# Rescheduling of start-up loads, raw weight-block traffic and the last half-layer magnitude test, with a 128-partition context tile

A Trainium2 kernel in raw Bass, reviewed for correctness before it was run.

## The reference

~~~python
import numpy as np
import jax
import jax.numpy as jnp
def _softmax(x, axis=-1):
    return jax.nn.softmax(x, axis=axis)
def _gelu(x):
    return jax.nn.gelu(x, approximate=True)
def _silu(x):
    return jax.nn.silu(x)
def _sigmoid(x):
    return jax.nn.sigmoid(x)
def _layernorm(x, axis=-1, eps=1e-05):
    m = jnp.mean(x, axis=axis, keepdims=True)
    v = jnp.var(x, axis=axis, keepdims=True)
    return (x - m) / jnp.sqrt(v + eps)
def _scatter_add(tgt, idx, src, axis=0):
    return tgt.at[idx].add(src)
def _segment_sum(src, seg, n):
    return jax.ops.segment_sum(src, seg, n)
kernel_name = 'mk_xattn_ffn_d1_seqx_r4_f8169c'
def setup_inputs(seed: int=0):
    np.random.seed(seed)
    _w = jnp.asarray
    def _rec_inputs():
        import jax
        import jax.numpy as jnp
        _rk = jax.random.key(seed)
        x = -0.000125 + 0.9999 * jax.random.normal(jax.random.fold_in(_rk, 1), (8, 256, 256), jnp.float32)
        _lenS = 256 - jax.random.randint(jax.random.fold_in(_rk, 7), (8,), 0, max(1, 256 // 4) + 1, jnp.int32)
        _lenS2 = 120 - jax.random.randint(jax.random.fold_in(_rk, 8), (8,), 0, max(1, 120 // 4) + 1, jnp.int32)
        _ctx_1024P = jax.random.normal(jax.random.fold_in(_rk, 11), (8, 16, 256), jnp.float32)
        _ctx_1024c = jax.random.dirichlet(jax.random.fold_in(_rk, 511), 0.3 * jnp.ones((16,), jnp.float32), (8, 120))
        _ctx_1024t = jnp.einsum('bsk,bkd->bsd', _ctx_1024c, _ctx_1024P)
        _ctx_1024t = _ctx_1024t * jax.lax.rsqrt(jnp.mean(jnp.square(_ctx_1024t)) + 1e-12) * 0.953939
        ctx_1024 = -1.78809e-06 + 0.0312453 * (_ctx_1024t + 0.3 * jax.random.normal(jax.random.fold_in(_rk, 611), (8, 120, 256), jnp.float32))
        return (x, ctx_1024)
    x, ctx_1024 = _rec_inputs()
    def _L0_xattn_setup():
        import jax, jax.numpy as jnp
        import numpy as np
        E, T, H, F = (16, 512, 256, 1024)
        key = jax.random.key(seed)
        kx, k1, k2, k3 = jax.random.split(key, 4)
        s = 1.0 / np.sqrt(H)
        return {'x': jax.random.normal(kx, (E, T, H), dtype=jnp.float32), 'w1': jax.random.normal(k1, (E, F, H), dtype=jnp.float32) * s, 'v1': jax.random.normal(k2, (E, F, H), dtype=jnp.float32) * s, 'w2': jax.random.normal(k3, (E, F, H), dtype=jnp.float32) * s}
    _L0_xattn_all = _L0_xattn_setup()
    _L0_xattn_in = {k: v for k, v in _L0_xattn_all.items() if k in ()}
    del _L0_xattn_all
    def _L0_ffn_setup():
        import jax, jax.numpy as jnp
        import numpy as np
        D_IN, D_HID = (256, 1024)
        def _ternary(key, shape):
            return jax.random.randint(key, shape, -1, 2).astype(jnp.float32)
        def _tlin(x, w, s):
            return jnp.einsum('bsi,oi->bso', x, w) * s
        key = jax.random.key(seed)
        ks = jax.random.split(key, 12)
        inv = lambda fan: 1.0 / np.sqrt(fan).astype(np.float32)
        return {'x': jax.random.normal(ks[0], (4, 512, D_IN), dtype=jnp.float32), 'w1_w': _ternary(ks[1], (D_HID, D_IN)), 'w1_s': jax.random.uniform(ks[2], (D_HID,), dtype=jnp.float32) * inv(D_IN), 'w2_w': _ternary(ks[3], (D_HID, D_IN)), 'w2_s': jax.random.uniform(ks[4], (D_HID,), dtype=jnp.float32) * inv(D_IN), 'h1_w': _ternary(ks[5], (D_HID, D_HID)), 'h1_s': jax.random.uniform(ks[6], (D_HID,), dtype=jnp.float32) * inv(D_HID), 'h2_w': _ternary(ks[7], (D_HID, D_HID)), 'h2_s': jax.random.uniform(ks[8], (D_HID,), dtype=jnp.float32) * inv(D_HID), 'w3_w': _ternary(ks[9], (D_IN, D_HID)), 'w3_s': jax.random.uniform(ks[10], (D_IN,), dtype=jnp.float32) * inv(D_HID)}
    _L0_ffn_all = _L0_ffn_setup()
    _L0_ffn_in = {k: v for k, v in _L0_ffn_all.items() if k in ('w1_w', 'w1_s', 'w2_w', 'w2_s', 'h1_w', 'h1_s', 'h2_w', 'h2_s', 'w3_w', 'w3_s')}
    del _L0_ffn_all
    return {'x': x, 'ctx_1024': ctx_1024, 'L0_ffn_w1_w': _L0_ffn_in['w1_w'], 'L0_ffn_w1_s': _L0_ffn_in['w1_s'], 'L0_ffn_w2_w': _L0_ffn_in['w2_w'], 'L0_ffn_w2_s': _L0_ffn_in['w2_s'], 'L0_ffn_h1_w': _L0_ffn_in['h1_w'], 'L0_ffn_h1_s': _L0_ffn_in['h1_s'], 'L0_ffn_h2_w': _L0_ffn_in['h2_w'], 'L0_ffn_h2_s': _L0_ffn_in['h2_s'], 'L0_ffn_w3_w': _L0_ffn_in['w3_w'], 'L0_ffn_w3_s': _L0_ffn_in['w3_s']}
def reference(x, ctx_1024, L0_ffn_w1_w, L0_ffn_w1_s, L0_ffn_w2_w, L0_ffn_w2_s, L0_ffn_h1_w, L0_ffn_h1_s, L0_ffn_h2_w, L0_ffn_h2_s, L0_ffn_w3_w, L0_ffn_w3_s):
    import jax
    import jax.numpy as jnp
    def _L0_xattn_ref(x, w1, v1, w2):
        import jax, jax.numpy as jnp
        import numpy as np
        E, T, H, F = (16, 512, 256, 1024)
        x1 = jnp.einsum('eth,efh->etf', x, w1)
        x2 = jnp.einsum('eth,efh->etf', x, v1)
        h = jax.nn.gelu(x1, approximate=True) * x2
        return jnp.einsum('etf,efh->eth', h, w2)
    def _L0_ffn_ref(x, w1_w, w1_s, w2_w, w2_s, h1_w, h1_s, h2_w, h2_s, w3_w, w3_s):
        import jax, jax.numpy as jnp
        import numpy as np
        D_IN, D_HID = (256, 1024)
        def _ternary(key, shape):
            return jax.random.randint(key, shape, -1, 2).astype(jnp.float32)
        def _tlin(x, w, s):
            return jnp.einsum('bsi,oi->bso', x, w) * s
        h = jax.nn.silu(_tlin(x, w1_w, w1_s)) * _tlin(x, w2_w, w2_s)
        h = jax.nn.gelu(_tlin(h, h1_w, h1_s), approximate=False)
        h = jax.nn.gelu(_tlin(h, h2_w, h2_s), approximate=False)
        return _tlin(h, w3_w, w3_s)
    x = x + _L0_xattn_ref(_layernorm(x, axis=-1), ctx_1024, ctx_1024, ctx_1024)
    x = x + _L0_ffn_ref(_layernorm(x, axis=-1), L0_ffn_w1_w, L0_ffn_w1_s, L0_ffn_w2_w, L0_ffn_w2_s, L0_ffn_h1_w, L0_ffn_h1_s, L0_ffn_h2_w, L0_ffn_h2_s, L0_ffn_w3_w, L0_ffn_w3_s)
    return x
_drawn_inputs = setup_inputs
def setup_inputs(seed=0):
    import zlib
    import numpy as np
    out = dict(_drawn_inputs(seed))
    spreads = {}
    factors = {}
    for name, (base, spread) in spreads.items():
        noise = np.random.default_rng([zlib.crc32(name.encode()), seed]).standard_normal(out[name].shape)
        drawn = base * np.exp(spread * noise) if base else spread * noise
        out[name] = jnp.asarray(drawn.astype(out[name].dtype))
    for name, factor in factors.items():
        out[name] = (out[name] * factor).astype(out[name].dtype)
    return out
~~~

## The kernel before

This version passed the check below.

Parts that the change does not touch are left out, as marked.

~~~python
import concourse.bass as bass
from concourse import mybir
from contextlib import ExitStack
NB = 8
TB = 256
D = 256
S = 120
F = 1024
NT = 4
TT = 512
NC = 2
EPS = 1e-5
NP = 7
FRESH = (0, 1, 5)
STORED = {2: 0, 3: 1, 4: 2, 1: 3, 0: 4, 5: 5, 6: 6, "A21": 7}
EIGHT = ((0, 0, 0, 0, (1, 0)), (1, 4, 4, 0, (1, 0)), (2, 0, 0, 0, (0, 0)), (3, 4, 4, 0, (0, 0)),
         (2, 8, 0, 1, (0, 1)), (3, 12, 4, 1, (0, 1)), (4, 8, 0, 1, (1, 1)), (5, 12, 4, 1, (1, 1)))
BANKS8 = ((4, 5, 0, 1), (2, 3, 4, 5), (4, 5, 0, 1), (4, 5, 2, 3))
FILLED = {(0, 0): 0, (0, 1): 16, (0, 2): 44, (1, 0): 60, (1, 1): 88, (1, 2): 116, (2, 0): 132}
ENTRIES = {(0, 0): 0, (0, 1): 6, (0, 2): 13, (1, 0): 14, (1, 1): 21, (1, 2): 28}
RING = 8
WRING = 3
TURN = ((0, 1, 2, 3, 4, 5), (0, 1, 2, 3, 4, 5), (4, 5, 0, 1, 2, 3), (2, 3, 4, 5, 0, 1))
SPIN = (20, 3, 3, 4, 4)
def xattn_ffn(nc, x, ctx_tok, ctx_feat, w1, w2, h1, h2, w3, cols, s3, out):
    f32, f32r, u16, i32 = mybir.dt.float32, mybir.dt.float32r, mybir.dt.uint16, mybir.dt.int32
    bf16 = mybir.dt.bfloat16
    ALU, ACT = mybir.AluOpType, mybir.ActivationFunctionType
    AX = mybir.AxisListType
    ctx = ExitStack()
    with ctx:
        def sb(name, shape, dt, where=ctx):
            return where.enter_context(nc.sbuf_tensor(name, shape, dt))
        def sem(name):
            return ctx.enter_context(nc.semaphore(name))
# ... lines 36 to 44 left out
        with early:
# ... lines 46 to 48 left out
            gx = sb("gx", [128, 2, D], f32, early)
            gct = sb("gct", [S, D], f32, early)
            gcf = sb("gcf", [128, 2, S], f32, early)
            gst = sb("gst", [128, 2, 6], f32, early)
            gmv = sb("gmv", [128, 2, 2], f32, early)
            grs = sb("grs", [128, 2], f32, early)
            gxn = sb("gxn", [128, 2, D], f32, early)
            gxt = sb("gxt", [128, 2, TB], f32, early)
            ggl = sb("ggl", [S, TB], f32, early)
            ghh = sb("ghh", [S, TB], f32, early)
            gX = sb("gX", [128, 2, TB], f32, early)
            gSL = sb("gSL", [128, TB], f32, early)
            gA = sb("gA", [128, 8, TB], f32, early)
            gB = sb("gB", [128, 8, TB], f32, early)
            gy = sb("gy", [128, 2, D], f32, early)
        xs = sb("xs", [128, 16, D], f32)
        H = [sb("H0", [128, 8, 2, TT], f32), sb("H1", [128, 8, 2, TT], f32)]
        early = ExitStack()
        with early:
            stage = [sb(f"stage{i}", [128, F], f32, early) for i in range(4)]
        TR = sb("TR", [128, RING, 2, TT], f32r)
        WR = [sb(f"WR{i}", [128, 4 * 512], f32r) for i in range(WRING)]
        W12 = sb("W12", [128, 2, 2, F], f32r)
        X = sb("X", [128, 2, 2, 2, TT], f32r)
        SL = sb("SL", [128, 2, TT], f32)
        Y = sb("Y", [128, 2, TT], f32)
        ct = sb("ct", [S, 2, 2, D], f32)
        cf = sb("cf", [128, 2, 2, 2, S], f32)
        xn = [sb(f"xn{i}", [128, 2, 2, D], f32) for i in range(2)]
        xt = sb("xt", [128, 2, 2, TB], f32)
        gl = sb("gl", [S, 2, TB], f32)
        hh = sb("hh", [S, 2, TB], f32)
        st = sb("st", [128, 2, 4, 2, 6], f32)
        mv = sb("mv", [128, 2, 4, 2, 2], f32)
        rs = sb("rs", [128, 2, 4, 2], f32)
        wS = {n: nc.dram_tensor(f"blocks_{n}", [NP + 1, 128, 4, 512], f32, kind="Internal").ap() for n in ("h1", "h2")}
        wL = nc.dram_tensor("last_w", [128, 8, D], f32, kind="Internal").ap()
        P = [ctx.enter_context(nc.psum_tensor(f"P{i}", [128, 512], f32)) for i in range(8)]
        s_x0 = [sem("s_in0a"), sem("s_in0b")]
        s_x = [sem(f"s_in{b}") for b in range(NB)]
        s_cf = [sem(f"s_cf{t}") for t in range(NT)]
        s_ct = [sem(f"s_ct{t}") for t in range(NT)]
        s_sc, s_s3 = sem("s_sc"), sem("s_s3")
        s_w12 = [sem(f"s_w12{i}") for i in range(4)]
        s_cp = sem("s_cp")
        s_raw = [sem(f"s_raw{i}") for i in range(8)]
        s_comb = sem("s_comb")
# ... lines 96 to 113 left out
        s_tab, s_ab, s_fl, s_fp, s_ft = sem("s_tab"), sem("s_ab"), sem("s_fl"), sem("s_fp"), sem("s_ft")
        g_w, g_in, g_out = sem("g_w"), sem("g_in"), sem("g_out")
        g_st, g_mv, g_ve, g_rs, g_xn, g_tr = (sem(f"g_{n}") for n in ("st", "mv", "ve", "rs", "xn", "tr"))
        g_xt, g_s, g_gl, g_h, g_o, g_x2 = (sem(f"g_{n}") for n in ("xt", "s", "gl", "h", "o", "x2"))
# ... lines 118 to 153 left out
        GELU = {(0, 1): 0, (1, 1): 4, (0, 0): 8, (1, 0): 12}
# ... lines 155 to 163 left out
        PLAIN = {0: (0, 0), 3: (1, 1), 5: (1, 0)}
        SUMS = {1: ((0, 1), (0, 0), (0, 0), 0), 2: ((1, 1), (0, 0), (0, 0), 4), 6: ((1, 0), (0, 0), (0, 0), 8),
# ... lines 166 to 168 left out
        AREA = ((1, 0, 1), (1, 1, 1), (1, 0, 0), (0, 0, 0), (0, 1, 0), (1, 1, 1), (0, 1, 0), (0, 0, 0))
# ... lines 170 to 180 left out
        ORDER = [("eight", i) for i in range(8)] + [("h", 0, s) for s in (0, 5, 6)]
        ORDER += [("again", i) for i in range(7)] + [("h", 1, 0), ("again", 7), ("h", 1, 5), ("h", 1, 6)]
        TESTS = len(ORDER)
        def tests_by(r):
            if r < 6:
                return ORDER.index(("eight", (0, 1, 4, 5, 6, 7)[r])) + 1
            n = 0
            for c in range(NC):
                for at in (0, 5, 6):
                    if ENTRIES[c, 1] + at <= r:
                        n = ORDER.index(("h", c, at)) + 1
            return n
        block = ctx.enter_context(nc.Block())
        @block.sync
        def _(eng):
            def load_x(b):
                eng.dma_start(xs[:, 2 * b:2 * b + 2, :], x_v[b]).then_inc(s_x[b], 16)
            def load_cf(t):
                if t >= 2:
                    eng.wait_ge(s_s, 2 * (t - 1))
                eng.dma_start(cf[:, t % 2, :, :, :], ctx_feat[:, t, :, :, :]).then_inc(s_cf[t], 16)
            def load_ct(t):
                if t >= 2:
                    eng.wait_ge(s_o, 2 * (t - 1))
                eng.dma_start(ct[:, t % 2, :, :], ctx_tok[:, 2 * t:2 * t + 2, :]).then_inc(s_ct[t], 16)
            def load_raw(q):
                if q in (3, 4):
                    eng.wait_ge(s_lo, 4 * (q - 2))
# ... lines 209 to 211 left out
            def block_out(L, i):
                s, blk = ((0, 0), (5, 1), (6, 3), ("A21", 2))[i]
                eng.dma_start(wS[("h1", "h2")[L]][STORED[s]], (h1, h2)[L][:, :, blk, :]).then_inc(s_blk[L][i], 16)
            def sums_out(q):
                eng.wait_ge(s_comb, 4 * (q + 1))
                dst = wS[("h1", "h2")[layer_of(q)]][0:4, :, q % 4, :].rearrange("s p o -> p s o")
                eng.dma_start(dst, raw(q)).then_inc(s_S[q], 16)
            def load_w8(r):
                i = (3, 2, 0, 1, 3, 2)[r]
                if r >= WRING:
# ... lines 222 to 225 left out
            def load_w(c, L, s):
                r = entry(c, L, s)
                reuse(r - WRING)
                if s in (0, 5, 6):
                    eng.wait_ge(s_blk[L][(0, 5, 6).index(s)], 16)
                else:
                    for q in range(8):
# ... lines 233 to 249 left out
                        eng.wait_ge(s_tf, fill(c, L, r - ENTRIES[c, L], 3) + 1)
                    else:
                        eng.wait_ge(s_tf, FILLED[c + 1, 0])
                eng.wait_ge(s_ab, tests_by(r))
            def load_check(i):
                if i >= 2:
                    eng.wait_ge(s_ab, ORDER.index(("again", i - 2)) + 1)
                else:
                    eng.wait_ge(s_s, 8)
                to = (xn[0], xt)[i % 2][:, :, :, :].rearrange("p a b d -> p (a b d)")
                j = i % 2
                if i < 4:
                    eng.dma_start(to, w12[j][:, i // 2, :]).then_inc(s_chk[j], 16)
                elif i < 6:
                    eng.dma_start(to.rearrange("p (k o) -> p k o", k=2), h2[:, 2 * j:2 * j + 2, 2, :]).then_inc(s_chk[j], 16)
                else:
                    eng.dma_start(to.rearrange("p (k o) -> p k o", k=4), w3[:, 4 * j:4 * j + 4, :]).then_inc(s_chk[j], 16)
            for j in range(2):
                eng.dma_start(xs[:, j, :], x_v[0, :, j, :]).then_inc(s_x0[j], 16)
            load_x(1)
            for i in range(4):
                eng.dma_start(stage[i][:, :], w12[i % 2][:, i // 2, :]).then_inc(s_w12[i], 16)
            load_x(2)
            load_x(3)
            eng.dma_start(sc[:, :], cols).then_inc(s_sc, 16)
            eng.wait_ge(s_w12[3], 16)
            block_out(0, 3)
            load_cf(1)
            load_ct(1)
            block_out(0, 2)
            load_raw(0)
            load_w8(0)
            load_raw(1)
            load_w8(1)
            block_out(0, 0)
            load_x(4)
            load_x(5)
            load_cf(2)
            load_ct(2)
            block_out(0, 1)
            load_w8(2)
            load_raw(2)
            load_x(6)
            load_x(7)
            load_raw(3)
            sums_out(0)
            load_w8(3)
            load_raw(4)
            load_cf(3)
            load_ct(3)
            sums_out(1)
            for i in range(3):
                block_out(1, i)
            eng.dma_start(s3b[:, :], s3.broadcast_to([128, D])).then_inc(s_s3, 16)
            eng.dma_start(wL, w3).then_inc(s_w3, 16)
            sums_out(2)
            load_w8(4)
            load_raw(5)
            sums_out(3)
            load_raw(7)
            sums_out(4)
            load_raw(6)
            load_w8(5)
            load_w(0, 1, 0)
            sums_out(5)
            load_w(0, 1, 1)
            sums_out(6)
            load_w(0, 1, 2)
            sums_out(7)
            for s in range(3, NP):
                load_w(0, 1, s)
            load_w3(0)
            for s in range(3):
                load_w(1, 0, s)
            for q in range(4):
                eng.wait_ge(s_y2, q + 1)
                b = (2, 3, 0, 1)[q]
                eng.dma_start(out_v[b], xs[:, 2 * b:2 * b + 2, :]).then_inc(s_out, 16)
            load_check(0)
            load_check(1)
# ... lines 330 to 336 left out
            for s in range(2, NP):
                load_w(1, 1, s)
            load_w3(1)
            for q in range(2):
                eng.wait_ge(s_y2, 4 + q + 1)
                eng.dma_start(out_v[6 + q], xs[:, 12 + 2 * q:14 + 2 * q, :]).then_inc(s_out, 16)
            for j in range(4):
                eng.wait_ge(s_y2, 6 + j + 1)
                eng.dma_start(out_v[4 + j // 2, :, j % 2, :], xs[:, 8 + j, :]).then_inc(s_out, 16)
            eng.wait_ge(s_ft, 1)
            v = eng.value_load(ft[0:1, 0:1].bitcast(i32))
            with eng.If(v != 0):
                eng.wait_ge(s_out, 16 * (NB + 2))
                for n, w in (("w1", w1), ("w2", w2), ("h1", h1), ("h2", h2), ("w3", w3)):
                    eng.dma_start(gw[n][:], w).then_inc(g_w, 16)
                for b in range(NB):
                    if b:
                        eng.wait_ge(g_out, 16 * b)
                    eng.dma_start(gx[:, :, :], x_v[b]).then_inc(g_in, 16)
                    eng.dma_start(gcf[:, :, :], ctx_feat[:, b // 2, :, b % 2, :]).then_inc(g_in, 16)
                    eng.dma_start(gct[:, :], ctx_tok[:, b, :]).then_inc(g_in, 16)
                    eng.wait_ge(g_y2, b + 1)
                    eng.dma_start(out_v[b], gx[:, :, :]).then_inc(g_out, 16)
                eng.wait_ge(g_out, 16 * NB)
            eng.wait_ge(s_out, 16 * (NB + 2))
        @block.gpsimd
        def _(eng):
            eng.memset(mhalf[:, :], -0.5).then_inc(s_mh, 1)
            eng.memset(ident[:, :], 0.0).then_inc(s_id, 1)
            eng.wait_ge(s_id, 1)
            eng.affine_select(out=ident[:, :], in_=ident[:, :], compare_op=ALU.not_equal, fill=1.0,
                              base=0, pattern=[[-1, 128]], channel_multiplier=1).then_inc(s_id, 1)
            eng.memset(ones[:, :], 1.0).then_inc(s_one, 1)
            eng.wait_ge(s_mh, 1)
            def rstd(norm, b, n):
                eng.wait_ge(s_mv[norm], b + 1)
                eng.tensor_scalar(rs[:, norm, b % 4, :], mv[:, norm, b % 4, :, 1], EPS, None, ALU.add).then_inc(s_ve, 1)
                eng.wait_ge(s_ve, n)
                eng.tensor_tensor(rs[:, norm, b % 4, :], rs[:, norm, b % 4, :], mhalf[:, :], ALU.pow).then_inc(s_rs[norm], 1)
            def rstds(n, *which):
                for norm, b in which:
# ... lines 378 to 392 left out
        def _(eng):
            def magnitude(i, a):
                if i:
                    eng.wait_ge(s_fl, i)
                if i in (0, 4):
                    eng.wait_ge(s_g, 8 + 2 * i)
                if i == ORDER.index(("again", 0)):
                    eng.wait_ge(s_g, 32)
                eng.activation(SL[:, :, :].rearrange("p a t -> p (a t)"), a, ACT.Abs).then_inc(s_ab, 1)
            def test_eight(i):
                r = EIGHT[i][0]
                half = 1 if i in (2, 3, 6, 7) else 0
                weights_in(eng, r)
                magnitude(ORDER.index(("eight", i)), WR[r % WRING][:, F * half:F * (half + 1)].bitcast(f32))
            def test_h(c, s):
                r = entry(c, 1, s)
                weights_in(eng, r)
                magnitude(ORDER.index(("h", c, s)), WR[r % WRING][:, F * c:F * (c + 1)].bitcast(f32))
            def test_again(i):
                eng.wait_ge(s_chk[i % 2], 16 * (i // 2 + 1))
                magnitude(ORDER.index(("again", i)), (xn[0], xt)[i % 2][:, :, :, :].rearrange("p a b d -> p (a b d)"))
            def table(func):
                eng.activation(spare[:, :], mhalf[:, :], func).then_inc(s_tab, 1)
# ... lines 416 to 436 left out
            def silu(t, m):
# ... lines 438 to 443 left out
                if g == 16:
                    eng.wait_ge(s_fl, ORDER.index(("h", 0, 6)) + 1)
                i = 2 * m
                eng.activation(SL[:, g % 2, :], P[TURN[t][i % 6]][:, :], ACT.Silu, scale=sc[:, m:m + 1]).then_inc(s_sl, 1)
# ... lines 448 to 473 left out
            def snap(c, L, s, m):
                to = {0: (0, 0), 1: (1, 0), 2: (0, 1)}[s]
                product_done(eng, c, L, s, m)
                if (c, L) == (0, 1) and s < 2:
                    area_left(eng, 0, to)
                eng.activation(tile(target(c, L), to, m), bank(c, L, s, m)[:, :], ACT.Copy).then_inc(s_sn, 1)
            def gelu(c, L, blk, m):
                col = 16 + 8 * L + 4 * blk[0] + m
                to = tile(target(c, L), blk, m)
                if blk == (1, 0):
                    product_done(eng, c, L, 6, m)
                    src = bank(c, L, 6, m)[:, :]
                else:
                    eng.wait_ge(s_cd, 12 * layer_no(c, L) + GELU[blk] + m + 1)
                    src = to
                eng.activation(to, src, ACT.Gelu, scale=sc[:, col:col + 1]).then_inc(s_ge, 1)
            def square(c, L):
                if (c, L) == (0, 1):
                    for i in range(4):
                        gelu8(7, i)
                for s in range(NP):
                    for i in range(4):
                        if s == 0 and L == 1 and c == 1:
                            gelu(c, 0, (1, 0), i)
                        if 1 <= s <= 3:
                            snap(c, L, s - 1, i)
                        if s < NP - 1:
                            hi(c, L, s + 1, i)
                        if s == 4:
                            gelu(c, L, (0, 1), i)
                        if s == 5:
                            gelu(c, L, (1, 1), i)
                        if s == 6:
                            gelu(c, L, (0, 0), i)
                            if L == 0:
                                hi(c, 1, 0, i)
                            else:
                                hi4(c, 1, i)
                        if i == 2 and L == 1 and s in (0, 5, 6):
                            test_h(c, s)
                        if i == 2 and (c, L) == (1, 0):
                            test_again(s)
                        if i == 2 and (c, L, s) == (1, 1, 1):
                            test_again(7)
            def eight(half):
                for i in range(4 * half, 4 * half + 4):
                    if i in (2, 6):
                        for m in range(4):
                            gelu8(i - 1, m)
                    for m in range(4):
                        if i in (0, 4):
                            hi8(4 * i // 2 + 4 + m)
                        if i == 6:
                            hi(0, 1, 0, m)
                        if i == 3 and m == 0:
                            copy_t(4)
                            copy_t(5)
                        if i == 5 and m == 0:
                            act_s(6)
                            act_s(7)
                        if m == 1:
                            test_eight(i)
                    if i == 0:
                        act_s(2)
                        act_s(3)
                    if i in (2, 6):
                        first(i)
                        first(i + 1)
                    if i == 3:
                        act_s(4)
                        act_s(5)
                    if i == 4:
                        copy_t(6)
                        copy_t(7)
            eng.wait_ge(s_mh, 1)
            def layer1(t):
                for m in range(8):
                    silu(t, m)
                    if t == 0 and m == 6:
                        copy_t(2)
                        copy_t(3)
                    if t == 1 and m >= 6:
                        first(m - 2)
                    if t < 2 and m % 2 == 1:
                        hi8(8 * t + m // 2)
                    if t == 3 and m % 2 == 1:
                        hi(1, 0, 0, m // 2)
            table(ACT.Gelu_apprx_tanh)
            eng.dma_start(cf[:, 0, :, :, :], ctx_feat[:, 0, :, :, :]).then_inc(s_cf[0], 16)
            eng.dma_start(ct[:, 0, :, :], ctx_tok[:, 0:2, :]).then_inc(s_ct[0], 16)
            copy_t(0)
            act_s(0)
            copy_t(1)
            copy_w(0)
            act_s(1)
            copy_w(1)
            copy_w(2)
            first(0)
            copy_w(3)
            first(1)
            table(ACT.Silu)
            eng.wait_ge(s_sc, 16)
            layer1(0)
            eight(0)
            for m in range(4):
                gelu8(3, m)
            layer1(1)
            eight(1)
            for c in range(NC):
                if c:
# ... lines 584 to 612 left out
        def _(eng):
            def stats(norm, b):
                if norm == 0 and b:
                    eng.wait_ge(s_x[b], 16)
                for j in range(2):
                    if norm == 0 and b == 0:
                        eng.wait_ge(s_x0[j], 16)
                    eng.bn_stats(st[:, norm, b % 4, j, :], xs[:, 2 * b + j, :]).then_inc(s_st[norm], 1)
                eng.wait_ge(s_st[norm], 2 * b + 2)
# ... lines 622 to 689 left out
            def total(c, L, blk, m):
# ... lines 691 to 695 left out
                eng.tensor_tensor(to, bank(c, L, s, m)[:, :], other, ALU.add).then_inc(s_cd, 1)
            def test(i):
                eng.wait_ge(s_ab, i + 1)
                a = SL[:, :, :].rearrange("p a t -> p (a t)")
                eng.scalar_tensor_tensor(out=a, in0=a, scalar=1.0, in1=a, op0=ALU.is_ge, op1=ALU.not_equal,
                                         accum_out=fl[:, i:i + 1]).then_inc(s_fl, 1)
            def square(c, L):
                for s in range(NP):
# ... lines 704 to 711 left out
                        lo(c, L, nxt, 2)
                        lo(c, L, nxt, 3)
                    if s == 2:
                        for i in range(4):
                            lo(c, L, 3, i)
                        for i in range(4):
                            add(c, L, 6, i)
                    if s in (4, 5):
                        for i in range(4):
                            total(c, L, ((0, 1), (1, 1))[s - 4], i)
                            lo(c, L, s + 1, i)
                    if s == 6:
                        for i in range(5):
                            if i < 4:
                                total(c, L, (0, 0), i)
                            if i >= 1:
                                if L == 0:
                                    lo(c, 1, 0, i - 1)
                                else:
                                    lo4(c, 1, i - 1)
                    if L == 1 and s in (0, 5, 6):
                        test(ORDER.index(("h", c, s)))
                    if (c, L) == (1, 0):
                        test(ORDER.index(("again", s)))
                    if (c, L, s) == (1, 1, 1):
                        test(ORDER.index(("again", 7)))
            def combine(q):
                r = raw(q)
                eng.wait_ge(s_raw[q], 16)
                eng.tensor_tensor(r[:, 3, :], r[:, 2, :], r[:, 3, :], ALU.add).then_inc(s_comb, 1)
                eng.tensor_tensor(r[:, 2, :], r[:, 0, :], r[:, 2, :], ALU.subtract).then_inc(s_comb, 1)
                eng.wait_ge(s_comb, 4 * q + 1)
                eng.tensor_tensor(r[:, 0, :], r[:, 3, :], r[:, 0, :], ALU.subtract).then_inc(s_comb, 1)
                eng.wait_ge(s_comb, 4 * q + 3)
                eng.tensor_tensor(r[:, 1, :], r[:, 1, :], r[:, 0, :], ALU.subtract).then_inc(s_comb, 1)
            def eight(half):
                for i in range(4 * half, 4 * half + 4):
                    for m in range(4):
                        if i in (0, 4):
                            lo8(4 * i // 2 + 4 + m)
                        if i == 6:
# ... lines 753 to 756 left out
                        gate(b + 1)
                    if i in (1, 5):
                        resid(b)
                        resid(b + 1)
                    if i == 2:
                        stats(0, 4)
                        stats(0, 5)
                    combine(i)
                    if i in (1, 5):
                        scale(1, b)
                        scale(1, b + 1)
                    if i in (2, 6):
                        second(b)
                        second(b + 1)
                    if i == 2:
                        scale(0, 4)
                        scale(0, 5)
                    if i in (3, 4):
                        gate(b)
                        gate(b + 1)
                    test(ORDER.index(("eight", i)))
            def last(c, half, q):
                t = 2 * c + half
                n = 4 * c + 2 * (1 - half) + q
                p = P[2 * (1 - half) + q]
                if n == 0:
                    eng.wait_ge(s_s3, 16)
                if q == 0:
                    eng.wait_ge(s_m4, 2 * c + (1 - half) + 1)
                else:
                    eng.wait_ge(s_tf, fill4(c, half, 7) + 1)
                y = Y[:, q, :].rearrange("p (j d) -> p j d", j=2)
                eng.tensor_tensor(y, p[:, :].rearrange("p (j d) -> p j d", j=2),
                                  s3b[:, :].rearrange("p (j d) -> p j d", j=1).broadcast_to([128, 2, D]), ALU.mult).then_inc(s_y, 1)
                eng.wait_ge(s_y, n + 1)
                r = xs[:, 4 * t + 2 * q:4 * t + 2 * q + 2, :]
                eng.tensor_tensor(r, y, r, ALU.add).then_inc(s_y2, 1)
            def final(j):
                eng.wait_ge(s_m4, 3 + j + 1)
                at = slice((j % 2) * D, (j % 2 + 1) * D)
                eng.tensor_tensor(Y[:, j // 2, at], P[2 + j][:, 0:D], s3b[:, :], ALU.mult).then_inc(s_y, 1)
# ... lines 798 to 839 left out
            layer1(0)
            eight(0)
            layer1(1)
            eight(1)
            for c in range(NC):
                if c:
# ... lines 846 to 867 left out
            with eng.If(v != 0):
                for b in range(NB):
                    eng.wait_ge(g_in, 48 * (b + 1))
                    for norm in range(2):
                        n = 2 * b + norm
# ... lines 873 to 900 left out
        def _(eng):
            def turn(norm, b):
                if norm == 0 and b >= 2:
                    eng.wait_ge(s_X1, b - 1)
                for j in range(2):
                    eng.wait_ge(s_xn[norm], 2 * b + j + 1)
                    for c in range(2):
                        out_ = eng.transpose(side(b)[:, c * TB + j * 128:c * TB + (j + 1) * 128],
                                             xn[norm][:, b % 2, j, c * 128:(c + 1) * 128], ident[:, :])
                out_.then_inc(s_tr[norm], 1)
            def score(b):
                eng.wait_ge(s_cf[b // 2], 16)
                eng.wait_ge(s_xt, b + 1)
                for c in range(2):
                    out_ = eng.matmul(side(b)[0:S, 0:TB], cf[:, (b // 2) % 2, c, b % 2, :], xt[:, b % 2, c, :],
                                      start=(c == 0), stop=(c == 1))
                out_.then_inc(s_s, 1)
            def weigh(b):
                eng.wait_ge(s_ct[b // 2], 16)
                eng.wait_ge(s_h, b + 1)
                for j in range(2):
                    out_ = eng.matmul(side(b)[:, j * D:(j + 1) * D], hh[:, b % 2, j * 128:(j + 1) * 128],
                                      ct[:, (b // 2) % 2, b % 2, :], start=True, stop=True)
                out_.then_inc(s_o, 1)
            def first_free(t, i):
                if i >= 6:
                    consumed(t, i - 6)
                elif t == 1:
                    if i < 2:
                        gelu_done(eng, 0, 0, 6 + i, 0)
                    else:
                        gelu_done(eng, 0, 0, i - 2, 0)
                elif t == 2:
                    if i < 2:
                        gelu_done(eng, 0, 1, 4 + i, 0)
                    else:
                        eng.wait_ge(s_y, i - 1)
                elif t == 3:
                    consumed(2, 10 + i)
            def consumed(t, i):
                if i % 2 == 0:
                    eng.wait_ge(s_sl, 8 * t + i // 2 + 1)
                else:
# ... lines 944 to 984 left out
            def square(c, L):
                for s in range(NP):
                    r = entry(c, L, s)
                    weights_in(eng, r)
                    for kk in range(4):
                        f = fill(c, L, s, kk)
                        eng.wait_ge(s_lo, f + 1)
                        for m in range(4):
# ... lines 993 to 995 left out
                            for h in range(2):
                                out_ = eng.matmul(bank(c, L, s, m)[:, :], WR[r % WRING][:, at:at + 128], TR[:, f % RING, h, :],
                                                  start=(s in FRESH and kk == 0 and h == 0), stop=(kk == 3 and h == 1),
                                                  skip_group_check=True)
                            if kk == 3 and m < 3:
                                out_.then_inc(s_p, 1)
# ... lines 1002 to 1011 left out
                    if m >= 2:
                        consumed_last(1, m)
                    else:
                        gelu_done(eng, 0, 0, m, 1)
            def attend8(i, kk):
                if (i, kk) == (0, 0):
                    score(2)
                    score(3)
                if (i, kk) == (1, 0):
                    weigh(2)
                    weigh(3)
                if (i, kk) == (2, 1):
                    turn(1, 2)
                    turn(1, 3)
                if (i, kk) == (3, 0):
                    turn(0, 4)
                    turn(0, 5)
                if (i, kk) == (3, 2):
                    score(4)
                    score(5)
                if (i, kk) == (4, 0):
                    turn(0, 6)
                    turn(0, 7)
                if (i, kk) == (4, 3):
                    score(6)
                    score(7)
                if (i, kk) == (5, 1):
                    weigh(6)
                    weigh(7)
                if (i, kk) == (6, 2):
                    turn(1, 6)
                    turn(1, 7)
            def eight(half):
                for i in range(4 * half, 4 * half + 4):
                    r, f0 = EIGHT[i][:2]
                    weights_in(eng, r)
                    for kk in range(4):
                        f = f0 + kk
                        eng.wait_ge(s_lo, f + 1)
                        for m in (2, 3, 0, 1) if (i, kk) == (6, 0) else range(4):
                            if kk == 0 and i % 2 == 0:
                                bank_free8(i, m)
                            at = kk * 512 + m * 128
                            for h in range(2):
                                out_ = eng.matmul(bank8(i, m)[:, :], WR[r % WRING][:, at:at + 128], TR[:, f % RING, h, :],
                                                  start=(i % 2 == 0 and kk == 0 and h == 0), stop=(i % 2 == 1 and kk == 3 and h == 1),
                                                  skip_group_check=True)
                            if i % 2 == 1 and kk == 3 and m < 3:
                                out_.then_inc(s_p, 1)
# ... lines 1061 to 1065 left out
            def layer4(c, half, k, js=range(4)):
# ... lines 1067 to 1071 left out
                for j in js:
# ... lines 1073 to 1079 left out
                    for h in range(2):
                        out_ = eng.matmul(P[n][:, at], TR[:, f % RING, h, j * 128:(j + 1) * 128],
                                          WR[r % WRING][:, k * D:(k + 1) * D], start=(k == 0 and h == 0 and (own or j % 2 == 0)),
                                          stop=(k == 7 and h == 1), skip_group_check=True)
                    if k == 7 and (j == 1 or (c, half) == (1, 0)):
                        out_.then_inc(s_m4, 1)
                    elif j == 3:
                        out_.then_inc(s_tf, 1)
            def spin(n):
                for _ in range(n):
                    eng.matmul(P[5][:, 0:256], pad[:, 0:128], pad[:, :], start=True, stop=True)
            def attend(t, i):
                if (t, i) == (0, 10):
# ... lines 1093 to 1100 left out
            def layer1(t):
                if t:
                    eng.wait_ge(s_X1, 2 * t + 2)
                for i in range(16):
# ... lines 1105 to 1108 left out
                    attend(t, i)
            pad = ident[:, :].bitcast(bf16)
            eng.wait_ge(s_id, 2)
            spin(SPIN[0])
# ... lines 1113 to 1132 left out
            layer1(0)
            eight(0)
            layer1(1)
            eight(1)
            for c in range(NC):
                if c:
                    square(c, 0)
                square(c, 1)
                for half in (1, 0):
                    if (c, half) == (1, 0):
# ... lines 1143 to 1145 left out
                        eng.wait_ge(s_fl, TESTS)
                        eng.matmul(P[7][0:1, 0:TESTS], ones[:, :], fl[:, :], start=True, stop=True).then_inc(s_fp, 1)
                        for j in range(4):
                            for k in range(4, 8):
# ... lines 1150 to 1158 left out
            with eng.If(v != 0):
                eng.wait_ge(g_w, 16 * 5)
                for b in range(NB):
# ... lines 1162 to 1174 left out
                    for j in range(2):
                        out_ = eng.matmul(P[2][:, j * D:(j + 1) * D], ghh[:, j * 128:(j + 1) * 128], gct[:, :], start=True, stop=True)
                    out_.then_inc(g_o, 1)
                    turned(1)
# ... lines 1179 to 1198 left out
                    for j in range(2):
                        for k in range(8):
                            out_ = eng.matmul(P[5][:, j * D:(j + 1) * D], gA[:, k, j * 128:(j + 1) * 128], gw["w3"][:, k, :],
                                              start=(k == 0), stop=(k == 7))
                    out_.then_inc(g_m3, 1)
_INS = ["x", "ctx_tok", "ctx_feat", "w1", "w2", "h1", "h2", "w3", "cols", "s3"]
def kernel(x, ctx_1024, L0_ffn_w1_w, L0_ffn_w1_s, L0_ffn_w2_w, L0_ffn_w2_s, L0_ffn_h1_w, L0_ffn_h1_s,
           L0_ffn_h2_w, L0_ffn_h2_s, L0_ffn_w3_w, L0_ffn_w3_s):
    import numpy as np
    import concourse.bacc as bacc
    from concourse.bass_utils import run_bass_kernel_spmd
    def by_input(w):
        w = np.asarray(w)
        return w.T.reshape(-1, 128, w.shape[0]).transpose(1, 0, 2)
    def by_block(w):
        w = np.asarray(w).T.reshape(2, 4, 128, 2, 512)
        return w.transpose(2, 1, 3, 0, 4).reshape(128, 4, 4, 512)
    c = np.asarray(ctx_1024)
    arrays = {
        "x": np.asarray(x).reshape(NB * TB, D),
        "ctx_tok": c.transpose(1, 0, 2),
        "ctx_feat": c.reshape(NT, 2, S, 2, 128).transpose(4, 0, 3, 1, 2),
        "w1": by_input(L0_ffn_w1_w), "w2": by_input(L0_ffn_w2_w),
        "h1": by_block(L0_ffn_h1_w), "h2": by_block(L0_ffn_h2_w),
        "w3": by_input(L0_ffn_w3_w),
        "cols": np.concatenate([np.asarray(s).reshape(8, 128).T for s in
                                (L0_ffn_w1_s, L0_ffn_w2_s, L0_ffn_h1_s, L0_ffn_h2_s)], axis=1),
        "s3": np.asarray(L0_ffn_w3_s).reshape(1, D),
    }
    nc = bacc.Bacc("TRN2", target_bir_lowering=False, num_devices=1)
    given, args = {}, []
    for name in _INS:
        a = np.ascontiguousarray(arrays[name])
        given[f"in_{name}"] = a
        args.append(nc.dram_tensor(f"in_{name}", a.shape, mybir.dt.from_np(a.dtype), kind="ExternalInput").ap())
    args.append(nc.dram_tensor("out", (NB * TB, D), mybir.dt.float32, kind="ExternalOutput").ap())
    xattn_ffn(nc, *args)
    r = run_bass_kernel_spmd(nc, [given], core_ids=[0])
    return r.results[0]["out"].reshape(NB, TB, D)
~~~

## The change

The change smooths the start of the kernel and the passage from the split first hidden layer into the second. The token-major context is padded to 128 partitions so that its load spreads over all DMA engines, and the first feature-major context load moves to the sync queue. Raw weight blocks 5 and 7 and weight entry 4 are fetched ahead of the h2 block copies. The eighth weight-range test moves out of the busy end of `eight(1)` into the first step of `square(0, 1)` on both ScalarE and VectorE, and one pair of transposes is issued one step later.

~~~diff
--- before.py
+++ after.py
@@ -71,9 +71,9 @@
         W12 = sb("W12", [128, 2, 2, F], f32r)
         X = sb("X", [128, 2, 2, 2, TT], f32r)
         SL = sb("SL", [128, 2, TT], f32)
         Y = sb("Y", [128, 2, TT], f32)
-        ct = sb("ct", [S, 2, 2, D], f32)
+        ct = sb("ct", [128, 2, 2, D], f32)
         cf = sb("cf", [128, 2, 2, 2, S], f32)
         xn = [sb(f"xn{i}", [128, 2, 2, D], f32) for i in range(2)]
         xt = sb("xt", [128, 2, 2, TB], f32)
         gl = sb("gl", [S, 2, TB], f32)
@@ -266,8 +266,9 @@
                     eng.dma_start(to.rearrange("p (k o) -> p k o", k=4), w3[:, 4 * j:4 * j + 4, :]).then_inc(s_chk[j], 16)
             for j in range(2):
                 eng.dma_start(xs[:, j, :], x_v[0, :, j, :]).then_inc(s_x0[j], 16)
             load_x(1)
+            load_cf(0)
             for i in range(4):
                 eng.dma_start(stage[i][:, :], w12[i % 2][:, i // 2, :]).then_inc(s_w12[i], 16)
             load_x(2)
             load_x(3)
@@ -297,17 +298,17 @@
             load_raw(4)
             load_cf(3)
             load_ct(3)
             sums_out(1)
+            load_raw(5)
+            load_w8(4)
+            sums_out(2)
+            sums_out(3)
+            load_raw(7)
             for i in range(3):
                 block_out(1, i)
             eng.dma_start(s3b[:, :], s3.broadcast_to([128, D])).then_inc(s_s3, 16)
             eng.dma_start(wL, w3).then_inc(s_w3, 16)
-            sums_out(2)
-            load_w8(4)
-            load_raw(5)
-            sums_out(3)
-            load_raw(7)
             sums_out(4)
             load_raw(6)
             load_w8(5)
             load_w(0, 1, 0)
@@ -353,9 +354,9 @@
                     if b:
                         eng.wait_ge(g_out, 16 * b)
                     eng.dma_start(gx[:, :, :], x_v[b]).then_inc(g_in, 16)
                     eng.dma_start(gcf[:, :, :], ctx_feat[:, b // 2, :, b % 2, :]).then_inc(g_in, 16)
-                    eng.dma_start(gct[:, :], ctx_tok[:, b, :]).then_inc(g_in, 16)
+                    eng.dma_start(gct[:, :], ctx_tok[0:S, b, :]).then_inc(g_in, 16)
                     eng.wait_ge(g_y2, b + 1)
                     eng.dma_start(out_v[b], gx[:, :, :]).then_inc(g_out, 16)
                 eng.wait_ge(g_out, 16 * NB)
             eng.wait_ge(s_out, 16 * (NB + 2))
@@ -490,8 +491,9 @@
             def square(c, L):
                 if (c, L) == (0, 1):
                     for i in range(4):
                         gelu8(7, i)
+                    test_eight(7)
                 for s in range(NP):
                     for i in range(4):
                         if s == 0 and L == 1 and c == 1:
                             gelu(c, 0, (1, 0), i)
@@ -530,9 +532,9 @@
                             copy_t(5)
                         if i == 5 and m == 0:
                             act_s(6)
                             act_s(7)
-                        if m == 1:
+                        if m == 1 and i < 7:
                             test_eight(i)
                     if i == 0:
                         act_s(2)
                         act_s(3)
@@ -558,9 +560,9 @@
                         hi8(8 * t + m // 2)
                     if t == 3 and m % 2 == 1:
                         hi(1, 0, 0, m // 2)
             table(ACT.Gelu_apprx_tanh)
-            eng.dma_start(cf[:, 0, :, :, :], ctx_feat[:, 0, :, :, :]).then_inc(s_cf[0], 16)
+            eng.wait_ge(s_x0[1], 16)
             eng.dma_start(ct[:, 0, :, :], ctx_tok[:, 0:2, :]).then_inc(s_ct[0], 16)
             copy_t(0)
             act_s(0)
             copy_t(1)
@@ -728,8 +730,10 @@
                                 if L == 0:
                                     lo(c, 1, 0, i - 1)
                                 else:
                                     lo4(c, 1, i - 1)
+                    if (c, L, s) == (0, 1, 0):
+                        test(ORDER.index(("eight", 7)))
                     if L == 1 and s in (0, 5, 6):
                         test(ORDER.index(("h", c, s)))
                     if (c, L) == (1, 0):
                         test(ORDER.index(("again", s)))
@@ -773,9 +777,10 @@
                         scale(0, 5)
                     if i in (3, 4):
                         gate(b)
                         gate(b + 1)
-                    test(ORDER.index(("eight", i)))
+                    if i < 7:
+                        test(ORDER.index(("eight", i)))
             def last(c, half, q):
                 t = 2 * c + half
                 n = 4 * c + 2 * (1 - half) + q
                 p = P[2 * (1 - half) + q]
@@ -919,9 +924,9 @@
                 eng.wait_ge(s_ct[b // 2], 16)
                 eng.wait_ge(s_h, b + 1)
                 for j in range(2):
                     out_ = eng.matmul(side(b)[:, j * D:(j + 1) * D], hh[:, b % 2, j * 128:(j + 1) * 128],
-                                      ct[:, (b // 2) % 2, b % 2, :], start=True, stop=True)
+                                      ct[0:S, (b // 2) % 2, b % 2, :], start=True, stop=True)
                 out_.then_inc(s_o, 1)
             def first_free(t, i):
                 if i >= 6:
                     consumed(t, i - 6)
@@ -1028,9 +1033,9 @@
                     turn(0, 5)
                 if (i, kk) == (3, 2):
                     score(4)
                     score(5)
-                if (i, kk) == (4, 0):
+                if (i, kk) == (4, 1):
                     turn(0, 6)
                     turn(0, 7)
                 if (i, kk) == (4, 3):
                     score(6)
@@ -1215,9 +1220,9 @@
         return w.transpose(2, 1, 3, 0, 4).reshape(128, 4, 4, 512)
     c = np.asarray(ctx_1024)
     arrays = {
         "x": np.asarray(x).reshape(NB * TB, D),
-        "ctx_tok": c.transpose(1, 0, 2),
+        "ctx_tok": np.pad(c.transpose(1, 0, 2), ((0, 128 - S), (0, 0), (0, 0))),
         "ctx_feat": c.reshape(NT, 2, S, 2, 128).transpose(4, 0, 3, 1, 2),
         "w1": by_input(L0_ffn_w1_w), "w2": by_input(L0_ffn_w2_w),
         "h1": by_block(L0_ffn_h1_w), "h2": by_block(L0_ffn_h2_w),
         "w3": by_input(L0_ffn_w3_w),
~~~

## The check

The check is the build for the chip, then a run in the instruction-level simulator with its race detector on. The run must end, and the outputs must be finite and agree with the reference within bounds. The ways it can end:

A. it passes
B. a data race: two accesses to the same memory (SBUF, PSUM or DRAM) that nothing orders, a PSUM bank conflict among them
C. a semaphore race: a wait that different increments can meet, or an increment or clear that is not ordered with a wait and can change what the wait sees
D. deadlock or hang: instructions wait on each other for ever, whether the build finds the cycle, the simulator stops, or the run times out
E. NaN or inf turns up in an output or on the way
F. wrong values: finite, but they differ from the reference by more than the check allows
G. a read of memory that was never written or still holds another tile's data, or an access out of bounds
H. the build refuses the kernel: no space, an operand or instruction that the hardware rules do not allow, or a check of the builder such as low-precision accumulation
I. the chip stops the program with an error

## The review, before the run

**Moved test: ScalarE against VectorE (least trust).** `ORDER` gives ("eight", 7) index 7 and ("h", 0, 0) index 8. `magnitude(i, a)` begins with `if i: eng.wait_ge(s_fl, i)`. The only visible increment of `s_fl` is the one in VectorE's `test`, once per test.

ScalarE in `square(0, 1)` now runs `gelu8(7, 0..3)` and then `test_eight(7)`. The latter needs `s_fl >= 7`, which tests 0 to 6 in `eight` supply. It raises `s_ab` to 8, so this part is sound.

At s = 0 ScalarE then issues `hi(0, 1, 1, 0)`, `hi(.., 1)` and `hi(.., 2)`. At the end of i = 2 it reaches `if i == 2 and L == 1 and s in (0, 5, 6): test_h(c, s)`. That is `magnitude(8)`, which waits for `s_fl >= 8`. `hi(0, 1, 1, 3)` is issued only afterwards, at i = 3.

VectorE at s = 0 runs the partly hidden block that ends with `lo(c, L, nxt, 2)` and `lo(c, L, nxt, 3)`. Only then does it reach the new `if (c, L, s) == (0, 1, 0): test(ORDER.index(("eight", 7)))`. The other branches supply `lo` of 3, 5, 6 and the next layer, so the hidden block must serve s = 0, 1, 3 with nxt = 1, 2, 4.

`lo` must wait for `hi` of the same fill. TensorE waits only with `eng.wait_ge(s_lo, f + 1)` and then reads both halves, `TR[:, f % RING, h, :]`. `FILLED[0, 1]` is 16, so `lo(0, 1, 1, 3)` is fill 23 and needs the 24th `hi`.

The cycle is therefore:
- ScalarE before `hi` 23 waits for `s_fl = 8`.
- VectorE before test 7 waits for `hi` 23.
- TensorE and the sync queue then stall behind these two.

Before the change, test 7 was the last act of VectorE's `eight(1)`, so `s_fl` reached 8 without any `hi` of this square. The "again" tests avoid the cycle because each waits only for the test at the end of the previous step.

**WR reuse.** `load_w(0, 1, 2)` overwrites `WR[2]`, and its `reuse` waits for `tests_by(5) = 8` on `s_ab`. The later `test_eight(7)` is still protected. Its `s_ab` does not depend on that load, so there is no cycle here.

**SL.** Each magnitude write waits for the previous test's read through `s_fl`. Layer 1 at g = 16 waits for 11 tests. Safe.

**Sync queue order.** `load_raw(5)` now precedes `sums_out(2)`. Its reuse wait is hidden. If raw slot 5 needed `s_S[2]` or an ordering that `sums_out(2)` gave for free, this would be a second hang or a race. `load_raw(7)` stays after `sums_out(3)` and `load_raw(6)` after `sums_out(4)`. `load_w8(4)` reuses `WR[1]`, last used at i = 1.

**Start-up.** `load_cf(0)` raises `s_cf[0]` by 16 once, replacing the ScalarE copy. ScalarE's added wait on `s_x0[1]` is met by sync's second DMA. Safe.

**Context layout.** `ct` has 128 partitions, the padded input has 128 rows, and the matmul takes `ct[0:S, ...]` against `hh` on S partitions. The fallback reads `ctx_tok[0:S, b, :]`. The padding is never read, and the tile's bytes per partition are unchanged. Safe.

**Transposes.** `turn(0, 6)` and `turn(0, 7)` move from (4, 0) to (4, 1). Fills 8 to 11 come from `layer1(1)`, so TensorE's step (4, 1) does not need these transposes. `copy_t(6)` follows in the same semaphore order, and `score(6)` is still later at (4, 3). Safe.

**Numerics.** No arithmetic changes.

Chances: A 8%, B 4%, C 1%, D 83%, E 0.5%, F 1.5%, G 1%, H 1%, I 0%.

Forecast: D

## The result

The version deadlocked.

~~~text
DeadlockException: Deadlock detected!
simulate(): machine quiescent with 25 timeline(s) still parked — deadlock:
  core 0 I-156: parked on SemWait { wait: SyncWait { sync_type: semaphore, id: 194, ant_name: Some("s_ab"), wait_mode: sem_ge_imm, wait_value: Some(9), wait_reg: None }, receive_overhead_ns: 0 }
  core 0 I-2215: parked on SemWait { wait: SyncWait { sync_type: semaphore, id: 181, ant_name: Some("s_hi"), wait_mode: sem_ge_imm, wait_value: Some(24), wait_reg: None }, receive_overhead_ns: 7 }
  core 0 I-2217: parked on DeviceAcquire { device: Engine { engine: DVE, component: WAIT_STAGE }, role: OTHER, parts: DeviceParts { mask: 65535, mode: 0 } }
  core 0 I-2219: parked on DeviceAcquire { device: Engine { engine: DVE, component: WAIT_STAGE }, role: OTHER, parts: DeviceParts { mask: 65535, mode: 0 } }
  core 0 I-2222: parked on DeviceAcquire { device: Engine { engine: DVE, component: WAIT_STAGE }, role: OTHER, parts: DeviceParts { mask: 65535, mode: 0 } }
  core 0 I-3962: parked on DeviceAcquire { device: Engine { engine: PE, component: WAIT_STAGE }, role: OTHER, parts: DeviceParts { mask: 65535, mode: 0 } }
  core 0 I-3962: parked on SemWait { wait: SyncWait { sync_type: semaphore, id: 182, ant_name: Some("s_lo"), wait_mode: sem_ge_imm, wait_value: Some(24), wait_reg: None }, receive_overhead_ns: 29 }
  core 0 I-3963: parked on DeviceAcquire { device: Engine { engine: PE, component: WAIT_STAGE }, role: OTHER, parts: DeviceParts { mask: 65535, mode: 0 } }
  core 0 I-3964: parked on DeviceAcquire { device: Engine { engine: PE, component: WAIT_STAGE }, role: OTHER, parts: DeviceParts { mask: 65535, mode: 0 } }
  core 0 I-3965: parked on DeviceAcquire { device: Engine { engine: PE, component: WAIT_STAGE }, role: OTHER, parts: DeviceParts { mask: 65535, mode: 0 } }
  core 0 I-3966: parked on DeviceAcquire { device: Engine { engine: PE, component: WAIT_STAGE }, role: OTHER, parts: DeviceParts { mask: 65535, mode: 0 } }
  core 0 I-3967: parked on DeviceAcquire { device: Engine { engine: PE, component: WAIT_STAGE }, role: OTHER, parts: DeviceParts { mask: 65535, mode: 0 } }
  core 0 I-3968: parked on DeviceAcquire { device: Engine { engine: PE, component: WAIT_STAGE }, role: OTHER, parts: DeviceParts { mask: 65535, mode: 0 } }
  core 0 I-3969: parked on DeviceAcquire { device: Engine { engine: PE, component: WAIT_STAGE }, role: OTHER, parts: DeviceParts { mask: 65535, mode: 0 } }
  core 0 I-436: parked on SemWait { wait: SyncWait { sync_type: semaphore, id: 197, ant_name: Some("s_ft"), wait_mode: sem_ge_imm, wait_value: Some(1), wait_reg: None }, receive_overhead_ns: 8 }
[cut]
~~~

## The repair

A later version passed the same check. Against the failing version:

~~~diff
--- before.py
+++ after.py
@@ -505,19 +505,19 @@
                             gelu(c, L, (0, 1), i)
                         if s == 5:
                             gelu(c, L, (1, 1), i)
                         if s == 6:
                             gelu(c, L, (0, 0), i)
                             if L == 0:
                                 hi(c, 1, 0, i)
                             else:
                                 hi4(c, 1, i)
-                        if i == 2 and L == 1 and s in (0, 5, 6):
+                        if i == (3 if s == 0 else 2) and L == 1 and s in (0, 5, 6):
                             test_h(c, s)
                         if i == 2 and (c, L) == (1, 0):
                             test_again(s)
                         if i == 2 and (c, L, s) == (1, 1, 1):
                             test_again(7)
             def eight(half):
                 for i in range(4 * half, 4 * half + 4):
                     if i in (2, 6):
                         for m in range(4):
~~~

## Why

**The fault.** Two additions moved test 7, and one untouched line sits between them. On ScalarE, `square(0, 1)` now starts with four `gelu8(7, i)` calls and `test_eight(7)`. On VectorE, `if (c, L, s) == (0, 1, 0):` / `test(ORDER.index(("eight", 7)))` comes at the end of step s = 0. The untouched line, on ScalarE, is `if i == 2 and L == 1 and s in (0, 5, 6):`, which calls `test_h(c, s)`.

**Code order on ScalarE.**
- `test_eight(7)` waits for `s_fl` at 7, which tests 0 to 6 supply, and raises `s_ab` to 8.
- At s = 0 it issues `hi(c, L, s + 1, i)` for i = 0, 1, 2.
- Still at i = 2 it reaches `test_h(0, 0)`. `ORDER.index(("h", 0, 0))` is 8, so `magnitude` runs `eng.wait_ge(s_fl, i)` with 8.
- `hi(0, 1, 1, 3)` stands after that, at i = 3.

**Code order on VectorE.** At s = 0 it issues its `lo` calls for step 1, ending with `lo(c, L, nxt, 3)`. Test 7 follows, and it is the eighth increment of `s_fl`.

So ScalarE waits, ahead of its last `hi` for step 1, for test 7. VectorE waits, ahead of test 7, for that `hi`.

**The numbers match.** `FILLED[(0, 1)]` is 16, with four fills to a step, so step 1 has fills 20 to 23. The tool shows a wait on `s_hi` for 24, with further instructions queued behind it in the DVE wait stage. That is `lo` of fill 23, waiting for the 24th `hi`. TensorE is parked on `s_lo` at 24, which is `eng.wait_ge(s_lo, f + 1)` at s = 1, kk = 3.

The wait on `s_ab` for 9 is also downstream. `tests_by(6)` is 9, and sync first asks for it in `load_w(0, 1, 3)`, when `WR[0]` is reused. VectorE's own wait for 9, in test 8, lies later than the place where it is parked.

ScalarE's own line is not among those printed, but its place can be bounded. VectorE is parked at 24 rather than at 21 to 23, so `hi` was issued through fill 22. In the printed loop only `test_h` stands between that `hi` and the next one for (0, 1, 0). Its `weights_in` cannot be the block, because TensorE had already passed the same entry and reached step 1.

**The repair.** The one changed line, `if i == (3 if s == 0 else 2) and L == 1 and s in (0, 5, 6):`, moves `test_h` at s = 0 to after `hi` of i = 3. ScalarE then issues fill 23 before it waits for `s_fl` at 8. VectorE finishes its `lo` calls and runs test 7, which needs only `s_ab` at 8, already given. `s_fl` reaches 8, `magnitude(8)` runs, and VectorE's test 8 gets its `s_ab` of 9.

This cures the cycle by reordering; no wait is dropped. The line also shifts `test_h(1, 0)`, which was not in the cycle: it waits for 18 on `s_fl`, and "again" 6 gives that at the end of `square(1, 0)`. The repair leaves the other edits of the change in place and the check passes: the `ct` padding, `load_cf(0)`, the sync reordering and the later `turn`. They are therefore not the cause.

**Not settled.** The bodies of `hi`, `lo` and `fill`, the start of `reuse`, and the condition on VectorE's `lo` block at s = 0, are left out and inferred from the counts and the calls. Which queue owns I-156 is inferred from its value.

## On a chip

It would hang on a chip as well, because the cycle lies in the program's own semaphore waits and two in-order engines, not in a checker's rule. The Trainium skill's page on debugging hangs lists an unsatisfiable set of semaphore waits as a cause of hangs, and its PSUM page calls the ScalarE and VectorE queues strict FIFO. No chip run is shown.

## The review in hindsight

The forecast was right, and the deciding step was to place the moved test among its neighbours on both engines. The review gave `("eight", 7)` index 7 and `("h", 0, 0)` index 8. It then noted that `test_h` at i = 2 waits for `s_fl >= 8` while "`hi(0, 1, 1, 3)` is issued only afterwards, at i = 3".

On VectorE it placed `lo(c, L, nxt, 3)` ahead of the new test. From `FILLED[0, 1]` = 16 it worked out fill 23 and "the 24th `hi`", and the tool printed exactly that value.

The condition on that `lo` block is left out of the listing. The review filled the gap soundly: the visible branches supply steps 3, 5, 6 and the next layer, so the hidden block must supply 1, 2 and 4.

It also gave the reason why the earlier version was free of the cycle: test 7 then ended `eight(1)` and needed no `hi` that ScalarE issues inside `square(0, 1)`. Its wording "without any `hi` of this square" is a little too wide, since ScalarE's `eight` already issues `hi(0, 1, 0, m)` at i = 6, but the conclusion does not depend on that.

## What to carry to other kernels

When a step of a two-engine handshake is moved to a later place, write the operations of both engines in code order around the new place, with the semaphore values beside them. A chain such as `s_fl`, where each test waits for the one before, makes the next, unmoved test depend on the moved one. Check that the producer engine does not reach that next wait before it has issued what the consumer needs on the way to the moved step. Here one position in an inner loop, i = 2 against i = 3, decided between a hang and a pass.
